# A change to a kernel

A Trainium2 kernel in raw Bass. Each change is traced through the code before it is run; then its result is given, and at the end why.

## The inputs

From the reference program:

~~~python
kernel_name = 'mk_vit_tower_d1_tok_img768_r4_225d26'
~~~

The reference program's inputs, by name, type and shape:

~~~text
x: float32 [64, 3, 224, 224]
L0_tok_W: float32 [192, 768]
L0_tok_b: float32 [192]
L0_tok_ln_w: float32 [192]
L0_tok_ln_b: float32 [192]
L0_attn_Wqkv: float32 [576, 192]
L0_attn_Wproj: float32 [192, 192]
L0_attn_bproj: float32 [192]
L0_attn_s_q: float32 []
L0_attn_s_k: float32 []
L0_attn_s_v: float32 []
L0_attn_s_attn: float32 []
L0_attn_s_after: float32 []
L0_ffn_enc_w: float32 [192, 64]
L0_ffn_enc_b: float32 [64]
L0_ffn_sw_w: float32 [64, 8]
L0_ffn_sw_b: float32 [8]
L0_ffn_w1: float32 [8, 192, 64]
L0_ffn_b1: float32 [8, 64]
L0_ffn_w2: float32 [8, 64, 192]
L0_ffn_b2: float32 [8, 192]
~~~

## The kernel

This version passes the check below. Parts that the changes do not touch are left out, as marked.

~~~python
import numpy as np
import concourse.bass as bass
import concourse.mybir as mybir
from contextlib import ExitStack
IMAGES, PATCH, GRID, EMBED, HEADS, EXPERTS, HIDDEN = 64, 16, 14, 192, 12, 8, 64
SEQ = GRID * GRID
FAN_IN = 3 * PATCH * PATCH
KC = FAN_IN // 128
GI = 4
GROUPS = IMAGES // GI
TOK = GI * SEQ
TT = 112
NT = TOK // TT
HALF = TOK // 2
KEYS = SEQ // 2
DH = EMBED // HEADS
PAIRS = HEADS // 2
SLOTS = GI * PAIRS
LO = EMBED - 128
FF = EXPERTS * HIDDEN
FC = FF // 128
# ... lines 22 to 24 left out
C_IDENT, C_RAMP, C_SEL = 0, TT, TT + EXPERTS
# ... lines 26 to 29 left out
C_ALL = C_EPS + 1
# ... lines 31 to 46 left out
class Group:
    def __init__(self, loop, offset, parity):
        self.loop, self.offset, self.parity = loop, offset, parity
    def count(self, per_group, k):
        return self.loop * per_group + (self.offset * per_group + k)
def stages(loop, offset, parity):
    found = []
    for back in range(3):
        n = offset - back
        there = not isinstance(loop, int) or 0 <= n < GROUPS
        found.append(Group(loop, n, (parity + back) % 2) if there else None)
    return found
# ... lines 59 to 72 stand in the diff
def embeds_of(slot):
    for t, (span, end) in enumerate(zip(EMBED_SPAN, EMBED_END)):
        step = slot - (end + 1 - span)
        if 0 <= step < span:
            return [(t, j) for j in range(KC) if j * span // KC == step]
    return []
def at(slots, slot):
    return [t for t, s in enumerate(slots) if s == slot]
# ... lines 81 to 107 left out
RESID = [15, 16, 17, 21, 22, 28, 29]
JOIN3 = [15, 17, 17, 21, 23, 29, 29]
NORM3 = [16, 18, 18, 22, 25, 30, 30]
# ... lines 111 to 124 stand in the diff
    return 0 if t in PARTS[0] else 1
def vit_tower_kernel(nc, x, tok_w, tok_b, ln_w, ln_b, w_qkv, w_proj, b_proj, s_q, s_k, s_v, s_attn,
                     s_after, enc_w, enc_b, sw_w, sw_b, w1, b1, w2, b2, const, out):
# ... lines 128 to 131 left out
    with ctx:
        def sb(name, shape, dtype):
            return ctx.enter_context(nc.sbuf_tensor(name, shape, dtype))
        def pb(name, shape):
            return ctx.enter_context(nc.psum_tensor(name, shape, f32))
        def sem(name):
            return ctx.enter_context(nc.semaphore(name))
        const_sb = sb("const_sb", [128, C_ALL], f32)
# ... lines 140 to 147 left out
        raw_p_b = sb("raw_p_b", [LO + 1, EMBED], f32)
        raw_24 = sb("raw_24", [24, 2 * EMBED], f32)
        scratch_a = sb("scratch_a", [128, 2 * EMBED], f32)
        scratch_b = sb("scratch_b", [128, 2 * EMBED], f32)
        wq_hi_a = sb("wq_hi_a", [128, 576], f32r)
        wq_lo_a = sb("wq_lo_a", [128, 576], f32r)
        wq_hi_b = sb("wq_hi_b", [128, 576], f32r)
        wq_lo_b = sb("wq_lo_b", [128, 576], f32r)
        w1_hi_a = sb("w1_hi_a", [128, FF], f32r)
# ... lines 157 to 176 stand in the diff
        ident_b = sb("ident_b", [TT, TT], bf16)
        scal = sb("scal", [128, 5], f32)
        rec = sb("rec", [128, 5], f32)
# ... lines 180 to 209 left out
        f_hi = sb("f_hi", [128, 2, TOK], f32r)
        f_lo = sb("f_lo", [128, 2, TOK], f32r)
        f_b = sb("f_b", [128, 2, TOK], f32r)
        f_c = sb("f_c", [LO + EXPERTS, 2, TOK], f32r)
        rows8 = sb("rows8", [128, 3, TOK], i8)
        q_a = sb("q_a", [128, TOK], bf16)
        q_b = sb("q_b", [LO, TOK], bf16)
        k_a = sb("k_a", [128, 2, TOK], bf16)
        k_b = sb("k_b", [LO, 2, TOK], bf16)
        v8 = sb("v8", [KEYS, GI, 2 * EMBED], i8)
        v_pad = sb("v_pad", [KEYS, 2 * GI, PAIRS, 2, 32], bf16)
        relu8 = sb("relu8", [KEYS, 2, 2, 2 * SEQ], u8)
# ... lines 222 to 230 stand in the diff
        expd = sb("expd", [TT, NT, EXPERTS], f32)
        top = sb("top", [TT, NT], f32)
        score = sb("score", [TT, NT, EXPERTS], f32)
        score2 = sb("score2", [TT, NT, EXPERTS], f32)
# ... lines 235 to 238 left out
        one_t = sb("one_t", [128, TOK], bf16)
        hid = sb("hid", [128, FC, TOK], f32)
# ... lines 241 to 246 left out
        proj_ps = pb("proj_ps", [128, 512])
        route_ps = pb("route_ps", [128, 512])
        loaded = [sem(f"loaded{n}") for n in range(4)]
        set_dve = sem("set_dve")
        set_pe = sem("set_pe")
        set_pool = sem("set_pool")
# ... lines 253 to 285 left out
        dve_mv3 = sem("dve_mv3")
        pool_ve3 = sem("pool_ve3")
# ... lines 288 to 295 stand in the diff
        spread_out = sem("spread_out")
        up_made = sem("up_made")
# ... lines 298 to 303 left out
        for s in range(SLOTS):
            TURNS += [(1, t) for t in at(TURN2, s)] + [(2, t) for t in at(TURN3, s)]
            TURNS += [(3, t) for t in at(TURN3, s + SLOTS)]
        class Turns:
            def before(self, groups, n):
                return self.value(groups) + sum(groups[TURNS[m][0] - 1] is not None for m in range(n))
            def value(self, groups):
# ... lines 311 to 315 left out
                for i in range(any_.offset + back):
                    st = stages(0, i, i % 2)
# ... lines 318 to 322 left out
        WIDE += [(s, 3, gelu_out, 8, n + 1) for n, s in enumerate(UP) if n % 2 == 0]
        WIDE += [(s, 3, result, NT, t + 1) for t, s in enumerate(DOWN) if t % 2]
# ... lines 325 to 332 stand in the diff
            users = sorted(users, key=lambda x: x[0])
            assert len({x[0] for x in users}) == len(users)
            back, g = next((n, g) for n, g in enumerate(groups) if g is not None)
            number, loop = g.offset + back, g.loop
            n = [x[0] for x in users].index(slot)
            while True:
                n -= 1
                if n < 0:
                    n, number = len(users) - 1, number - 1
                    groups = stages(loop, number, number % 2)
                    if isinstance(loop, int) and number < 0:
                        return
                _, stage, signal, per_group, k = users[n]
                if groups[stage - 1] is not None:
                    return wait(eng, signal, groups[stage - 1].count(per_group, k))
        block = ctx.enter_context(nc.Block())
        def column(ap, n):
            return ap.rearrange("(a b) -> a b", b=1)
        bias_loads = [(const_sb[:, :], const)]
        bias_loads += [(raw_24[8 * j:8 * j + 8, 0:EMBED], b2) for j in range(3)]
        bias_loads += [(raw_24[:, EMBED:2 * EMBED], tok_b.partition_broadcast(24))]
        embed_loads = [(we[:, :, :], tok_w),
                       (lnw[:, :], ln_w.partition_broadcast(TT)), (lnb[:, :], ln_b.partition_broadcast(TT))]
        attention_loads = [(scal[:, n:n + 1], s.partition_broadcast(128))
                           for n, s in enumerate((s_q, s_k, s_v, s_attn, s_after))]
        attention_loads += [
            (raw_q_a[:, :], w_qkv[0:128, :]),
            (raw_q_b[0:LO, :], w_qkv[128:EMBED, :]), (raw_q_b[LO:128, :], w_qkv[128:EMBED, :]),
            (raw_p_a[:, :], w_proj[0:128, :]), (raw_p_b[0:LO, :], w_proj[128:EMBED, :]),
            (raw_p_b[LO:LO + 1, :], b_proj.rearrange("(a b) -> a b", a=1)),
# ... lines 363 to 375 stand in the diff
                eng.wait_ge(loaded[n], 16 * len(all_loads[n]))
        def is_first(g):
            return isinstance(g.loop, int) and g.offset == 0
        @block.sync
        def _(sync):
            def load_tile(g, t):
                wait(sync, embedded, g.count(NT, t + 1 - NT))
# ... lines 383 to 385 left out
            def load(which, lot):
                for dst, src in lot:
                    sync.dma_start(dst, src).then_inc(loaded[which], 16)
# ... lines 389 to 397 left out
            def body(one, two, three):
                for s in range(SLOTS + 2):
                    if three:
                        for t in at(DOWN, s - 2):
                            sync.wait_ge(result, three.count(NT, t + 1))
                            row = three.loop + three.offset if not isinstance(three.loop, int) else three.offset
                            sync.dma_start(out[row, t], out_sb[:, (three.parity + t) % 2]).then_inc(
                                stored[(three.parity + t) % 2], 16)
                    if one:
                        for t in at(EMBED_END, s - 1):
                            if isinstance(one.loop, int) and one.offset == GROUPS - 1:
# ... lines 409 to 415 stand in the diff
        def _(pe):
            ident = const_sb[0:TT, C_IDENT:C_IDENT + TT]
            def router_product():
                come(pe, 3)
# ... lines 420 to 427 stand in the diff
                for n, (w, a) in enumerate(terms):
                    w, a = w[:, left], a
                    lhs, rhs = (a, w) if moving == "weights" else (w, a)
                    last = pe.matmul(dst, lhs, rhs, start=n == 0, stop=n == 4)
                return last
            def embed(g, t, j):
                dst = embed_ps[0:TT, 0:EMBED]
                if j == 0:
                    pe.wait_ge(x_in[t], g.count(16, 16))
                    wait(pe, act_y, g.count(NT, t))
                pe.matmul(dst, x_sb[:, t, j], we[:, j], start=j == 0, stop=False)
                if j == KC - 1:
                    if is_first(g) and t == 0:
                        pe.wait_ge(set_dve, SET_EMBED)
                    pe.matmul(dst, first24[:, :], rows24[:, 1], start=False, stop=True).then_inc(embedded, 1)
            def turn(groups, n):
# ... lines 444 to 449 left out
                wait(pe, dve_lo, turns.before(groups, n))
                rows = src[:, (g.parity + t) % 2]
                pe.transpose(turn_ps[:, 0:TT], rows[:, 0:128], ident)
                pe.transpose(turn_ps[0:LO, TT:2 * TT], rows[:, 128:EMBED], ident).then_inc(turned, 1)
            def rows(g, m, half):
                tiles = 4 if half == 0 else NT
# ... lines 456 to 462 left out
            def need_split(g, last_turn):
                pe.wait_ge(dve_lo, turns.before(stages(g.loop, g.offset, g.parity), last_turn + 1))
            def values(g, n):
                tiles = 4 if n < 2 else NT
                need_split(g, max(i for i, x in enumerate(TURNS) if x[0] == 1 and x[1] < tiles))
                for c in range(2):
                    cols = slice(n * SEQ + c * KEYS, n * SEQ + (c + 1) * KEYS)
                    last = split_product(wide_ps[0:KEYS, EMBED * c:EMBED * (c + 1)], wq_hi_a, wq_lo_a,
                                         wq_hi_b, wq_lo_b, slice(384, 576), a_hi[:, g.parity, cols],
                                         a_lo[:, g.parity, cols], a_b[:, g.parity, cols], "weights")
                last.then_inc(rows_made, 1)
            def step(groups, g, slot, what):
                empty(pe, WIDE, groups, slot)
                if what[0] == "rows":
                    rows(g, *what[1:])
                else:
                    values(g, what[1])
            def head_rows(pair):
                return ("a", 32 * pair) if pair < 4 else ("b", 32 * (pair - 4))
            def qk(g, u):
# ... lines 483 to 489 left out
                wait(pe, act_relu, g.count(SLOTS, u))
                for c in range(2):
                    for which in range(2):
                        rows = slice(row + 32 * which, row + 32 * which + 32)
                        keys = k[rows, odd, n * SEQ + c * KEYS:n * SEQ + (c + 1) * KEYS]
                        last = pe.matmul(scores_ps[0:KEYS, which, c * SEQ:(c + 1) * SEQ], keys,
                                         q[rows, n * SEQ:(n + 1) * SEQ], start=True, stop=True)
                last.then_inc(qk_made, 1)
            def av_ready(g, k):
                n, group = divmod(k, AVS)
                pe.wait_ge(prob_out, g.count(SLOTS, PAIRS * n + AV_PAIRS[group][-1] + 1))
                if group == 0:
                    pe.wait_ge(v_clip, g.count(GI, n + 1))
                    wait(pe, heads_out, g.count(GI, n))
            def av(g, k):
                n, group = divmod(k, AVS)
                for step in range(4):
                    odd, c = divmod(step, 2)
                    for pair in AV_PAIRS[group]:
# ... lines 509 to 511 left out
                        last = pe.matmul(heads_ps[row:row + 32, col:col + SEQ],
                                         v_pad[:, 2 * n + c, pair, odd],
                                         prob[:, u % RING, pair % 2, c * SEQ:(c + 1) * SEQ].bitcast(f8),
                                         start=step == 0, stop=step == 3)
                last.then_inc(av_made, 1)
            def project(groups, g, t):
                image = (TT * (t + 1) - 1) // SEQ
                pe.wait_ge(heads_clip, g.count(GI, image + 1))
# ... lines 520 to 537 stand in the diff
                    this = max(i for i, x in enumerate(TURNS) if x[0] == 2 and x[1] < tiles)
                    i = g.offset + 1
# ... lines 540 to 555 stand in the diff
                last.then_inc(spread, 1)
            def up(groups, g, n):
                part, m = divmod(n, FC)
                bank, users = (wide_ps, WIDE) if n % 2 == 0 else (route_ps, ROUTED)
                empty(pe, users, groups, UP[n])
                if m == 0:
                    pe.wait_ge(spread_out, g.count(2, part + 1))
                cols, left = part_cols(part), slice(128 * m, 128 * (m + 1))
                dst = bank[:, 0:cols.stop - cols.start]
                terms = [(w1_hi_a, f_hi), (w1_hi_a, f_lo), (w1_lo_a, f_hi), (w1_hi_b, f_b), (w1_lo_b, f_c)]
                for k, (w, a) in enumerate(terms):
                    last = pe.matmul(dst, w[:, left], a[:, g.parity, cols], start=k == 0, stop=k == 4)
                last.then_inc(up_made, 1)
            def down(groups, g, t):
# ... lines 570 to 572 left out
                dst, cols = bank[0:TT, 0:EMBED], slice(TT * t, TT * (t + 1))
                pe.matmul(dst, one_t[:, cols], rows24[:, 0], start=True, stop=False)
                for m in range(FC):
                    last = pe.matmul(dst, hid[:, m, cols], w2_sb[:, m], start=False, stop=m == FC - 1)
                last.then_inc(down_made, 1)
            come(pe, 0, 1)
            def body(*groups):
                one, two, three = groups
                for s in range(SLOTS):
                    if one and is_first(one) and s == min(FIRST_STEPS):
                        pe.wait_ge(set_dve, SET_ATTENTION)
                    if two and is_first(two) and s == ROUTER_PRODUCT:
                        router_product()
                    if two and is_first(two) and s == min(PROJ):
                        pe.wait_ge(set_dve, SET_ALL)
                    for g, late in ((two, 0), (three, SLOTS)):
                        if g:
                            for k in at(AV, s + late):
# ... lines 591 to 593 left out
                    if three and s <= EMBED_END[-1]:
                        for n in at(UP, s):
                            up(groups, three, n)
                    for n, (k, t) in enumerate(TURNS):
                        if k != 1 and TURN3[t] % SLOTS == s:
                            turn(groups, n)
# ... lines 600 to 608 stand in the diff
                    for t, j in work[:1]:
                        embed(one, t, j)
                    if three and s > EMBED_END[-1]:
                        for n in at(UP, s):
                            up(groups, three, n)
                    if three:
                        for part in at(ROUTE, s):
                            route(groups, three, part)
                    if two and s in SECOND_STEPS:
                        step(groups, two, s, SECOND_STEPS[s])
                    if three and s > EMBED_END[-1]:
                        for t in at(DOWN, s):
                            down(groups, three, t)
                    if three:
                        for part in at(SPREAD, s):
                            spread_choice(three, part)
                    for g, late in ((two, 0), (three, SLOTS)):
                        if g:
                            for t in at(PROJ, s + late):
# ... lines 628 to 630 left out
                    for g, late in ((two, 0), (three, SLOTS)):
                        if g:
                            for k in at(AV, s + late):
                                av(g, k)
# ... lines 635 to 641 stand in the diff
            else:
                wait(eng, up_made, g.count(8, -8))
        @block.scalar
        def _(act):
            act.wait_ge(set_pool, 1)
            act.activation(warm[:, :], warm[:, :], ACT.Gelu).then_inc(warmed, 1)
            def embed_evac(g, t):
                act.wait_ge(embedded, g.count(NT, t + 1))
                wait(act, act_n1, g.count(NT, t - 1))
                act.activation(y1[:, (g.parity + t) % 2], embed_ps[0:TT, 0:EMBED],
                               ACT.Copy).then_inc(act_y, 1)
            def norm1(g, t):
                half = (g.parity + t) % 2
                act.wait_ge(dve_nb1, g.count(NT, t + 1))
                wait(act, pool_m1, g.count(NT, t - 1))
                act.activation(n1[:, half], y1[:, half], ACT.Identity,
                               scale=rs1[:, t], bias=nb1[:, t]).then_inc(act_n1, 1)
            def high(groups, n):
# ... lines 660 to 669 left out
                last = act.activation(both[0:LO, g.parity, cols], turn_ps[0:LO, TT:2 * TT], ACT.Copy)
                if k != 1:
                    last = act.activation(f_c[0:LO, g.parity, cols], turn_ps[0:LO, TT:2 * TT], ACT.Copy)
                last.then_inc(act_hi, 1)
            def relu(g, u):
                act.wait_ge(qk_made, g.count(SLOTS, u + 1))
                wait(act, prob_out, g.count(SLOTS, u - 1))
                act.activation(relu8[:, u % 2], scores_ps[0:KEYS, :, 0:2 * SEQ], ACT.Relu,
                               scale=c_prob[0:KEYS, :]).then_inc(act_relu, 1)
            def step_evac(g, what):
                act.wait_ge(rows_made, g.count(EVACS, STEPS.index(what) + 1))
                if what[0] == "rows":
                    m, half = what[1:]
                    wait(act, rows_clip, g.count(6, clips_until(m, half) - 6))
                    act.activation(rows8[:, m, half * HALF:(half + 1) * HALF], wide_ps[:, 0:HALF],
                                   ACT.Identity, scale=inv_rows[:, m:m + 1]).then_inc(rows_out, 1)
                else:
                    n = what[1]
                    wait(act, v_clip, g.count(GI, n + 1 - GI))
                    act.activation(v8[:, n], wide_ps[0:KEYS, 0:2 * EMBED], ACT.Identity,
                                   scale=rec[0:KEYS, 2:3]).then_inc(rows_out, 1)
            def heads_evac(g, n):
                cols = slice(SEQ * n, SEQ * (n + 1))
                act.wait_ge(av_made, g.count(GI * AVS, AVS * (n + 1)))
                wait(act, heads_clip, g.count(GI, n + 1 - GI))
                act.activation(o8_a[:, cols], heads_ps[:, 0:SEQ], ACT.Identity, scale=c_out[:, :])
                act.activation(o8_b[:, cols], heads_ps[0:LO, SEQ:2 * SEQ], ACT.Identity,
                               scale=c_out[0:LO, :]).then_inc(heads_out, 1)
            def gelu(g, n):
# ... lines 699 to 702 left out
                if n == 0:
                    wait(act, down_made, g.count(NT, 0))
                act.activation(hid[:, m, cols], bank[:, 0:cols.stop - cols.start], ACT.Gelu,
                               bias=b1_sb[:, m:m + 1]).then_inc(gelu_out, 1)
            def body(*groups):
                one, two, three = groups
                for s in range(SLOTS):
                    for n, (k, t) in enumerate(TURNS):
                        if k == 1 and TURN2[t] == s:
                            high(groups, n)
                    if two:
                        relu(two, s)
                    if three:
                        for n in at(UP, s):
                            gelu(three, n)
                    if one:
                        for t in at(NORM1, s):
                            norm1(one, t)
                    if one and is_first(one) and s == min(FIRST_STEPS):
                        act.wait_ge(set_dve, SET_ATTENTION)
                    if two and is_first(two) and s == min(PROJ):
                        come(act, 3)
                    for n, (k, t) in enumerate(TURNS):
                        if k != 1 and TURN3[t] % SLOTS == s:
                            high(groups, n)
                    if one:
                        for t in at(EVAC1, s):
                            embed_evac(one, t)
                    if two and s in SECOND_STEPS:
                        step_evac(two, SECOND_STEPS[s])
                    if one and s in FIRST_STEPS:
                        step_evac(one, FIRST_STEPS[s])
                    for g, late in ((two, 0), (three, SLOTS)):
# ... lines 736 to 749 stand in the diff
                pool.tensor_tensor(ve[:, t], mv[:, t, 1:2], const_sb[0:TT, C_EPS:C_EPS + 1],
                                   ALU.add).then_inc(ve_sem, 1)
                pool.wait_ge(ve_sem, g.count(NT, t + 1))
                pool.tensor_tensor(rs[:, t], ve[:, t], const_sb[0:TT, C_HALFNEG:C_HALFNEG + 1],
                                   ALU.pow).then_inc(rs_sem, 1)
# ... lines 755 to 761 stand in the diff
                half = (g.parity + t) % 2
                pool.wait_ge(act_n1, g.count(NT, t + 1))
                pool.tensor_tensor(m1[:, half], n1[:, half], lnw[:, :], ALU.mult).then_inc(pool_m1, 1)
                pool.wait_ge(pool_m1, g.count(NT, t + 1))
                wait(pool, dve_h1, g.count(NT, t + 1 - 2 * NT))
                pool.tensor_tensor(h0[:, g.parity, t], m1[:, half], lnb[:, :], ALU.add).then_inc(pool_h0, 1)
            def body(*groups):
                one, two, three = groups
                for s in range(SLOTS):
                    if three:
                        for t in at(EXP, s):
                            power(three, t)
                    if two and is_first(two) and s == min(PROJ):
                        pool.wait_ge(set_dve, SET_ALL)
                    if one:
                        for t in at(JOIN1, s):
                            rstd(one, t, dve_mv1, mv1, ve1, rs1, pool_ve1, pool_rs1)
                    if one:
                        for t in at(JOIN2, s):
                            rstd(one, t, dve_mv2, mv2, ve2, rs2, pool_ve2, pool_rs2)
                    for g, late in ((two, 0), (three, SLOTS)):
                        if g:
                            for t in at(JOIN3, s + late):
                                rstd(g, t, dve_mv3, mv3, ve3, rs3, pool_ve3, pool_rs3)
# ... lines 786 to 792 stand in the diff
            def setup(ins):
                done[0] += 1
                ins.then_inc(set_dve, 1)
                dve.wait_ge(set_dve, done[0])
            def split_r(hi, lo, src):
                setup(dve.tensor_copy(hi, src))
                setup(dve.tensor_tensor(lo, src[0:lo.shape[0]], hi[0:lo.shape[0]].bitcast(f32), ALU.subtract))
            def split_b(parts, src, rest):
                setup(dve.tensor_copy(parts[0], src))
                setup(dve.tensor_tensor(rest, src, parts[0], ALU.subtract))
                setup(dve.tensor_copy(parts[1], rest))
                setup(dve.tensor_tensor(rest, rest, parts[1], ALU.subtract))
                setup(dve.tensor_copy(parts[2], rest))
            def set_embedding():
# ... lines 807 to 812 left out
                for j in (1, 2):
                    dst = scratch_b[0:24, :] if j == 1 else rows24[0:24].rearrange("p a b -> p (a b)")
# ... lines 815 to 818 left out
            def set_attention():
# ... lines 820 to 822 left out
                setup(dve.memset(wq_lo_b[LO:128, :].bitcast(f32), 0.0))
                setup(dve.reciprocal(rec[:, :], scal[:, :]))
                setup(dve.tensor_copy(inv_rows[:, 0:2], rec[:, 0:2]))
                setup(dve.tensor_copy(inv_rows[0:LO, 2:3], rec[0:LO, 0:1]))
                setup(dve.tensor_copy(inv_rows[LO:128, 2:3], rec[LO:128, 1:2]))
                setup(dve.tensor_scalar(products[:, 0:1], scal[:, 0:1], scal[:, 1:2], DH ** -0.5 / SEQ,
                                        ALU.mult, ALU.mult))
                setup(dve.tensor_scalar(c_prob[:, :], products[:, 0:1], rec[:, 3:4], None, ALU.mult))
                setup(dve.tensor_scalar(products[:, 1:2], scal[:, 3:4], scal[:, 2:3], E4_STEP,
                                        ALU.mult, ALU.mult))
                setup(dve.tensor_scalar(c_out[:, :], products[:, 1:2], rec[:, 4:5], None, ALU.mult))
# ... lines 834 to 845 stand in the diff
                split_r(w1_hi_b[:, :], w1_lo_b[0:LO, :], raw_1_b[:, :])
                setup(dve.tensor_copy(w1_lo_b[LO:LO + EXPERTS, :], const_sb[0:EXPERTS, C_SEL:C_SEL + FF]))
                setup(dve.tensor_copy(ident_b[:, :], const_sb[0:TT, C_IDENT:C_IDENT + TT]))
                setup(dve.tensor_copy(econst[:, :, :].rearrange("p a b -> p (a b)"),
# ... lines 850 to 866 stand in the diff
                dve.bn_stats(st1[:, t], y1[:, half]).then_inc(dve_st1, 1)
            def bias1(g, t):
# ... lines 869 to 871 left out
            def stats(g, t, src, src_sem, st, st_sem):
                dve.wait_ge(src_sem, g.count(NT, t + 1))
                dve.bn_stats(st[:, t], src[:, g.parity, t]).then_inc(st_sem, 1)
            def aggregated(groups, s):
                one, two, three = groups
                found = [(one, t, st1, mv1, dve_st1, dve_mv1) for t in at(JOIN1, s)]
# ... lines 878 to 881 left out
            def norm(groups, g, t, k, src, mv, rs, rs_sem, dst, dst_sem):
                dve.wait_ge(rs_sem, g.count(NT, t + 1))
                wait(dve, turned, before_turn(groups, g, t - 2, k))
# ... lines 885 to 901 left out
            def low(groups, n):
# ... lines 903 to 911 left out
                dve.tensor_tensor(both[LO:128, g.parity, cols], turn_ps[0:LO, TT:2 * TT],
                                  both[0:LO, g.parity, cols].bitcast(f32), ALU.subtract).then_inc(dve_lo, 1)
            def quantise(g, u):
                image, pair = divmod(u - RING, PAIRS)
                wait(dve, av_made, g.count(GI * AVS, AVS * image + 1 + (pair not in AV_PAIRS[0])))
# ... lines 917 to 920 left out
            def clip_rows(g, m, half):
                cols = slice(half * HALF, (half + 1) * HALF)
                dve.wait_ge(rows_out, g.count(EVACS, STEPS.index(("rows", m, half)) + 1))
                wait(dve, qk_made, g.count(SLOTS, (half + 1) * SLOTS // 2 - SLOTS))
                if m == 0:
                    last = dve.tensor_scalar(q_a[:, cols], rows8[:, 0, cols], -4.0, 3.0, ALU.max, ALU.min)
                elif m == 1:
                    for odd in range(2):
                        low_, high_ = bounds(slice(0, 128), odd)
                        last = dve.tensor_scalar(k_a[:, odd, cols], rows8[:, 1, cols], low_, high_,
                                                 ALU.max, ALU.min)
                else:
                    dve.tensor_scalar(q_b[:, cols], rows8[0:LO, 2, cols], -4.0, 3.0, ALU.max, ALU.min)
                    for odd in range(2):
                        low_, high_ = bounds(slice(LO, 128), odd)
                        last = dve.tensor_scalar(k_b[:, odd, cols], rows8[LO:128, 2, cols], low_, high_,
                                                 ALU.max, ALU.min)
                last.then_inc(rows_clip, 1)
            def clip_values(g, n):
                dve.wait_ge(rows_out, g.count(EVACS, STEPS.index(("values", n)) + 1))
                wait(dve, av_made, g.count(GI * AVS, AVS * (n + 1 - GI)))
                flat = v_pad[:, 2 * n:2 * n + 2].rearrange("k c p e d -> k (c p) (e d)")
                for e in range(2):
                    src = v8[:, n].rearrange("k (cp e d) -> k cp e d", e=2, d=DH)[:, :, e]
                    last = dve.tensor_scalar(flat[:, :, 48 * e:48 * e + DH], src, -4.0, 3.0, ALU.max, ALU.min)
                last.then_inc(v_clip, 1)
# ... lines 947 to 951 left out
            def clip_heads(g, n):
                cols = slice(SEQ * n, SEQ * (n + 1))
                dve.wait_ge(heads_out, g.count(GI, n + 1))
                wait(dve, projected, g.count(NT, 0))
                dve.tensor_scalar(o_a[:, cols], o8_a[:, cols], -4.0, 3.0, ALU.max, ALU.min)
                dve.tensor_scalar(o_b[0:LO, cols], o8_b[:, cols], -4.0, 3.0, ALU.max,
                                  ALU.min).then_inc(heads_clip, 1)
            def residual(g, t):
                dve.wait_ge(projected, g.count(NT, t + 1))
                wait(dve, result, g.count(NT, t + 1 - 2 * NT))
# ... lines 962 to 975 stand in the diff
                    ins.then_inc(choose, 1)
                    dve.wait_ge(choose, g.count(CHOICES, count[0]))
# ... lines 978 to 986 stand in the diff
                step(dve.tensor_scalar(score[:, tiles], below[:, tiles], 0.0, None, ALU.is_ge))
                step(dve.tensor_tensor(score2[:, tiles], score[:, tiles],
                                       ramp.broadcast_to([TT, n, EXPERTS]), ALU.mult))
                step(dve.tensor_reduce(best[:, tiles], score2[:, tiles], AX.X, ALU.max))
                step(dve.tensor_tensor(score[:, tiles], score2[:, tiles], wide(best[:, tiles]),
                                       ALU.is_equal))
# ... lines 993 to 999 stand in the diff
                dve.wait_ge(spread, g.count(2, part + 1))
                wait(dve, down_made, g.count(NT, 0))
                dve.tensor_copy(one_t[0:24, cols], route_ps[0:24, 0:width])
                dve.tensor_scalar(f_c[LO:LO + EXPERTS, g.parity, cols], route_ps[0:EXPERTS, 0:width], -1.0,
                                  None, ALU.add).then_inc(spread_out, 1)
            def sum_exp(g, part):
                tiles = slice(PARTS[part][0], PARTS[part][-1] + 1)
                dve.wait_ge(pool_exp, g.count(NT, PARTS[part][-1] + 1))
                dve.tensor_reduce(sume[:, tiles], expd[:, tiles], AX.X, ALU.add).then_inc(dve_sum, 1)
                dve.wait_ge(dve_sum, g.count(4, 2 * part + 1))
                dve.reciprocal(pmax[:, tiles], sume[:, tiles]).then_inc(dve_sum, 1)
            def finish(g, t):
# ... lines 1012 to 1018 left out
                wait(dve, stored[half], value)
                dve.scalar_tensor_tensor(out_sb[:, half], src, pmax[:, t:t + 1], h1[:, g.parity, t],
                                         ALU.mult, ALU.add).then_inc(result, 1)
            def body(*groups):
                one, two, three = groups
                for s in range(SLOTS + 1):
# ... lines 1025 to 1046 left out
                    for n, (g, t, _, _, st_sem, _) in enumerate(joined):
# ... lines 1048 to 1065 left out
                    for g, late in ((two, 0), (three, SLOTS)):
                        if g and s < SLOTS:
                            for n in at(HEADS_EVAC, s + late - 1):
                                clip_heads(g, n)
# ... lines 1070 to 1078 stand in the diff
                        if g and s < SLOTS:
                            for t in at(NORM3, s + late):
                                norm(groups, g, t, 2, h1, mv3, rs3, pool_rs3, xn3, dve_xn3)
# ... lines 1082 to 1088 stand in the diff
           L0_attn_s_q, L0_attn_s_k, L0_attn_s_v, L0_attn_s_attn, L0_attn_s_after, L0_ffn_enc_w,
           L0_ffn_enc_b, L0_ffn_sw_w, L0_ffn_sw_b, L0_ffn_w1, L0_ffn_b1, L0_ffn_w2, L0_ffn_b2):
    import numpy as _np
# ... lines 1092 to 1094 left out
    a = _np.asarray(x).reshape(GROUPS, GI, 3, GRID, PATCH, GRID, PATCH)
    a = a.transpose(0, 1, 3, 5, 2, 4, 6).reshape(GROUPS, NT, TT, KC, 128).transpose(0, 1, 4, 3, 2)
# ... lines 1097 to 1122 left out
~~~

## The check

Each version is built for the chip and then run in the instruction-level simulator with its race detector on. The run must end, and the outputs must be finite and agree with the reference within bounds. A version can fail by a data race, a semaphore race, a deadlock, NaN or inf, wrong values, a read of memory that it has not written, or a refusal by the build. The simulator fills memory that was never written with NaN and refuses most reads of bytes that still belong to an earlier tile. The race detector takes semaphore waits and drains, with what follows from them, as order. Queue order serves between TensorE's matmuls and transposes, except in the row-tile case below; on another engine it does not order a compute instruction's write after an earlier compute instruction's read, whatever the distance. It also counts as data races, when nothing orders them, two engines on one PSUM bank and 32-partition quadrant, reads included; two matmuls from different row tiles of one tiling mode into one bank and quadrant; and two Pool instructions in which different Q7 cores both read or both write the same 16 partitions, the cores being counted from each operand's start partition. A wait on an engine's compute instruction covers its earlier compute instructions. Most reads of SBUF or PSUM bytes last written under another tensor's name are refused, padding included.

## Change 1, to the kernel above

~~~diff
--- before.py
+++ after.py
@@ -59,14 +59,8 @@
 def wait(eng, sem, value):
     if not isinstance(value, int) or value > 0:
         eng.wait_ge(sem, value)
-LOOP_FROM, LOOP_TO = 4, 14
-def passes(eng, body):
-    for i in range(LOOP_FROM):
-        body(*stages(0, i, i % 2))
-    with eng.Fori(LOOP_FROM, LOOP_TO, 2) as i:
-        body(*stages(i, 0, 0))
-        body(*stages(i, 1, 1))
-    for i in range(LOOP_TO, GROUPS + 2):
+def passes(body):
+    for i in range(GROUPS + 2):
         body(*stages(0, i, i % 2))
 EMBED_SPAN = [2, 2, 2, 3, 2, 3, 2]
 EMBED_END = [sum(EMBED_SPAN[:t + 1]) - 1 for t in range(NT)]
@@ -111,14 +105,14 @@
 TURN3 = [18, 20, 22, 24, 26, 30, 32]
 PARTS = [range(0, 4), range(4, NT)]
 ROUTE = [2, 10]
-TURN_LOGITS = [4, 11]
-CHOOSE = [4, 11]
+CHOOSE = [3, 11]
 SPREAD = [5, 12]
 EXP = [4, 5, 6, 7, 12, 13, 14]
 SUMEXP = [8, 17]
 UP = [6, 6, 8, 9, 14, 15, 16, 17]
 DOWN = [10, 11, 12, 13, 18, 19, 22]
-CHOICES = 16
+STEPS_A_CHOICE = 9
+CHOICES = 2 * STEPS_A_CHOICE
 def part_cols(part):
     return slice(TT * PARTS[part][0], TT * (PARTS[part][-1] + 1))
 def part_of(t):
@@ -157,20 +151,18 @@
         w1_lo_a = sb("w1_lo_a", [128, FF], f32r)
         w1_hi_b = sb("w1_hi_b", [128, FF], f32r)
         w1_lo_b = sb("w1_lo_b", [LO + EXPERTS, FF], f32r)
-        wr_hi_a = sb("wr_hi_a", [128, EXPERTS], f32r)
-        wr_lo_a = sb("wr_lo_a", [128, EXPERTS], f32r)
-        wr_hi_b = sb("wr_hi_b", [128, EXPERTS], f32r)
-        wr_lo_b = sb("wr_lo_b", [128, EXPERTS], f32r)
+        wr_a = sb("wr_a", [128, 2, 2 * EXPERTS], f32r)
+        wr_b = sb("wr_b", [128, 2 * EXPERTS], f32r)
         wr_f = sb("wr_f", [128, 2, EXPERTS], f32)
         encw = sb("encw", [HIDDEN, EMBED + LO], f32)
         encb = sb("encb", [HIDDEN, 1], f32)
         sww = sb("sww", [HIDDEN, EXPERTS], f32)
-        swb = sb("swb", [EXPERTS, 1], f32)
-        br = sb("br", [EXPERTS, 1], f32)
+        swb = sb("swb", [TT, EXPERTS], f32)
+        br = sb("br", [TT, EXPERTS], f32)
         w2_sb = sb("w2_sb", [128, FC, EMBED], f32)
         b1_sb = sb("b1_sb", [128, FC], f32)
-        wp_a = sb("wp_a", [128, 3, EMBED], bf16)
-        wp_b = sb("wp_b", [LO + 1, 3, EMBED], bf16)
+        wp_a = sb("wp_a", [128, 2, EMBED], f32r)
+        wp_b = sb("wp_b", [LO + 1, 2, EMBED], f32r)
         rows24 = sb("rows24", [128, 2, EMBED], bf16)
         parts24 = sb("parts24", [24, 3, 2 * EMBED], bf16)
         first24 = sb("first24", [128, TT], bf16)
@@ -222,9 +214,8 @@
         prob = sb("prob", [KEYS, RING, 2, 2 * SEQ], u8)
         o8_a = sb("o8_a", [128, TOK], i8)
         o8_b = sb("o8_b", [LO, TOK], i8)
-        o_a = sb("o_a", [128, TOK], bf16)
-        o_b = sb("o_b", [LO + 1, TOK], bf16)
-        logits_t = sb("logits_t", [128, TOK], f32)
+        o_a = sb("o_a", [128, TOK], f32r)
+        o_b = sb("o_b", [LO + 1, TOK], f32r)
         logit = sb("logit", [TT, NT, EXPERTS], f32)
         below = sb("below", [TT, NT, EXPERTS], f32)
         econst = sb("econst", [TT, NT, EXPERTS], f32)
@@ -288,8 +279,6 @@
         pool_rs3 = sem("pool_rs3")
         dve_xn3 = sem("dve_xn3")
         routed = sem("routed")
-        logits_out = sem("logits_out")
-        logits_turned = sem("logits_turned")
         choose = sem("choose")
         pool_exp = sem("pool_exp")
         spread = sem("spread")
@@ -325,8 +314,7 @@
         PROJECTED = [(s, 2, dve_h1, NT, t + 1) for t, s in enumerate(PROJ) if s < SLOTS]
         PROJECTED += [(s - SLOTS, 3, dve_h1, NT, t + 1) for t, s in enumerate(PROJ) if s >= SLOTS]
         PROJECTED += [(s, 3, result, NT, t + 1) for t, s in enumerate(DOWN) if t % 2 == 0]
-        ROUTED = [(s, 3, logits_out, 2, n + 1) for n, s in enumerate(ROUTE)]
-        ROUTED += [(s, 3, choose, CHOICES, 8 * n + 1) for n, s in enumerate(TURN_LOGITS)]
+        ROUTED = [(s, 3, choose, CHOICES, STEPS_A_CHOICE * n + 1) for n, s in enumerate(ROUTE)]
         ROUTED += [(s, 3, spread_out, 2, n + 1) for n, s in enumerate(SPREAD)]
         ROUTED += [(s, 3, gelu_out, 8, n + 1) for n, s in enumerate(UP) if n % 2]
         def empty(eng, users, groups, slot):
@@ -363,13 +351,13 @@
         ]
         expert_loads = [
             (encw[:, 0:EMBED], enc_w), (encw[:, EMBED:EMBED + LO], enc_w[:, 128:EMBED]),
-            (encb[:, :], column(enc_b, HIDDEN)), (sww[:, :], sw_w), (swb[:, :], column(sw_b, EXPERTS)),
+            (encb[:, :], column(enc_b, HIDDEN)), (sww[:, :], sw_w), (swb[:, :], sw_b.partition_broadcast(TT)),
             (raw_1_a[:, :], w1[0:128, :]),
             (raw_1_b[0:LO, :], w1[128:EMBED, :]), (raw_1_b[LO:128, :], w1[128:EMBED, :]),
             (w2_sb[:, :, :], w2), (b1_sb[:, :], b1),
         ]
         all_loads = [bias_loads, embed_loads, attention_loads, expert_loads]
-        SET_EMBED, SET_ATTENTION, SET_ALL = 10, 23, 52
+        SET_EMBED, SET_ATTENTION, SET_ALL = 10, 23, 48
         ROUTER_PRODUCT, PREPARE_PROJECTION, PREPARE_EXPERTS = 4, 4, 7
         def come(eng, *which):
             for n in which:
@@ -409,7 +397,7 @@
                                 continue
                             nxt = Group(one.loop, one.offset + 1, 1 - one.parity)
                             load_tile(nxt, t)
-            passes(sync, body)
+            passes(body)
             for p in range(2):
                 sync.wait_ge(stored[p], 16 * (GROUPS * NT // 2))
         @block.tensor
@@ -420,8 +408,8 @@
                 pe.matmul(proj_ps[:, 0:EXPERTS], encw[:, 0:128], sww[:, :], start=True, stop=True)
                 pe.matmul(proj_ps[:, EXPERTS:2 * EXPERTS], encw[:, 128:EMBED + LO], sww[:, :],
                           start=True, stop=True)
-                pe.matmul(proj_ps[0:EXPERTS, 2 * EXPERTS:2 * EXPERTS + 1], sww[:, :], encb[:, :],
-                          start=True, stop=True).then_inc(set_pe, 1)
+                pe.matmul(proj_ps[0:TT, 2 * EXPERTS:3 * EXPERTS], encb[:, 0:1].broadcast_to([HIDDEN, TT]),
+                          sww[:, :], start=True, stop=True).then_inc(set_pe, 1)
             def split_product(dst, hi_a, lo_a, hi_b, lo_b, left, right_hi, right_lo, right_b, moving):
                 terms = [(hi_a, right_hi), (hi_a, right_lo), (lo_a, right_hi), (hi_b, right_b),
                          (lo_b, right_b)]
@@ -520,18 +508,20 @@
                 empty(pe, PROJECTED, groups, PROJ[t] % SLOTS)
                 dst = proj_ps[0:TT, 0:EMBED]
                 cols = slice(TT * t, TT * (t + 1))
-                for j in range(3):
+                for j in range(2):
                     pe.matmul(dst, o_a[:, cols], wp_a[:, j], start=j == 0, stop=False)
-                    last = pe.matmul(dst, o_b[:, cols], wp_b[:, j], start=False, stop=j == 2)
+                    last = pe.matmul(dst, o_b[:, cols], wp_b[:, j], start=False, stop=j == 1)
                 last.then_inc(projected, 1)
             def route(groups, g, part):
-                cols = part_cols(part)
                 empty(pe, ROUTED, groups, ROUTE[part])
                 need_split3(g, PARTS[part][-1] + 1)
-                split_product(route_ps[0:EXPERTS, 0:cols.stop - cols.start], wr_hi_a, wr_lo_a, wr_hi_b,
-                              wr_lo_b, slice(0, EXPERTS), f_hi[:, g.parity, cols],
-                              f_lo[:, g.parity, cols], f_b[:, g.parity, cols],
-                              "activations").then_inc(routed, 1)
+                for n, t in enumerate(PARTS[part]):
+                    cols = slice(TT * t, TT * (t + 1))
+                    dst = route_ps[0:TT, 2 * EXPERTS * n:2 * EXPERTS * (n + 1)]
+                    pe.matmul(dst, f_hi[:, g.parity, cols], wr_a[:, 0], start=True, stop=False)
+                    pe.matmul(dst, f_lo[:, g.parity, cols], wr_a[:, 1], start=False, stop=False)
+                    last = pe.matmul(dst, f_b[:, g.parity, cols], wr_b[:, :], start=False, stop=True)
+                last.then_inc(routed, 1)
             def need_split3(g, tiles):
                 this = max([i for i, x in enumerate(TURNS) if x[0] == 3 and x[1] < tiles], default=None)
                 if this is None:
@@ -540,16 +530,8 @@
                 else:
                     i = g.offset + 2
                 pe.wait_ge(dve_lo, turns.before(stages(g.loop, i, i % 2), this + 1))
-            def turn_logits(groups, g, part):
-                empty(pe, ROUTED, groups, TURN_LOGITS[part])
-                for n, t in enumerate(PARTS[part]):
-                    last = pe.matmul(route_ps[0:TT, EXPERTS * n:EXPERTS * (n + 1)],
-                                     logits_t[:, TT * t:TT * (t + 1)],
-                                     const_sb[:, C_IDENT:C_IDENT + EXPERTS],
-                                     start=True, stop=True)
-                last.then_inc(logits_turned, 1)
             def spread_choice(g, part):
-                pe.wait_ge(choose, g.count(CHOICES, 8 * (part + 1)))
+                pe.wait_ge(choose, g.count(CHOICES, STEPS_A_CHOICE * (part + 1)))
                 for n, t in enumerate(PARTS[part]):
                     last = pe.matmul(route_ps[:, TT * n:TT * (n + 1)], onehot3[:, t], ident_b[:, :],
                                      start=True, stop=True)
@@ -600,9 +582,6 @@
                     for n, (k, t) in enumerate(TURNS):
                         if k == 1 and TURN2[t] == s:
                             turn(groups, n)
-                    if three:
-                        for part in at(TURN_LOGITS, s):
-                            turn_logits(groups, three, part)
                     if one and s in FIRST_STEPS:
                         step(groups, one, s, FIRST_STEPS[s])
                     work = embeds_of(s) if one else []
@@ -635,7 +614,7 @@
                     if three and s <= EMBED_END[-1]:
                         for t in at(DOWN, s):
                             down(groups, three, t)
-            passes(pe, body)
+            passes(body)
         def reads_done(eng, g, k):
             if k == 1:
                 wait(eng, rows_made, g.count(EVACS, -EVACS))
@@ -736,14 +715,13 @@
                         if g:
                             for n in at(HEADS_EVAC, s + late):
                                 heads_evac(g, n)
-            passes(act, body)
+            passes(body)
         @block.gpsimd
         def _(pool):
             pool.memset(warm[:, :], 0.0).then_inc(set_pool, 1)
             pool.memset(v_pad[:, :, :, :, :], 0.0).then_inc(set_pool, 1)
             pool.memset(onehot3[:, :, :], 0.0).then_inc(set_pool, 1)
             pool.memset(one_t[:, :], 0.0).then_inc(set_pool, 1)
-            pool.memset(logits_t[:, :], 0.0).then_inc(set_pool, 1)
             come(pool, 0, 1)
             def rstd(g, t, mv_sem, mv, ve, rs, ve_sem, rs_sem):
                 pool.wait_ge(mv_sem, g.count(NT, t + 1))
@@ -755,7 +733,7 @@
             def power(g, t):
                 part = part_of(t)
                 if t == PARTS[part][0]:
-                    pool.wait_ge(choose, g.count(CHOICES, 8 * part + 3))
+                    pool.wait_ge(choose, g.count(CHOICES, STEPS_A_CHOICE * part + 4))
                     wait(pool, dve_sum, g.count(4, 2 * part - 2))
                 pool.tensor_tensor(expd[:, t], econst[:, t], below[:, t], ALU.pow).then_inc(pool_exp, 1)
             def affine(g, t):
@@ -786,7 +764,7 @@
                     if one:
                         for t in at(NORM1, s):
                             affine(one, t)
-            passes(pool, body)
+            passes(body)
         @block.vector
         def _(dve):
             done = [0]
@@ -834,12 +812,12 @@
             def set_projection():
                 setup(dve.tensor_copy(proj_scale[:, :], scal[:, 4:5]))
                 setup(dve.memset(proj_scale[LO:LO + 1, :], 1.0))
-                setup(dve.memset(o_b[LO:LO + 1, :], 1.0))
+                setup(dve.memset(o_b[LO:LO + 1, :].bitcast(f32), 1.0))
                 for parts, src, scale in ((wp_a, raw_p_a, scal[:, 4:5]), (wp_b, raw_p_b, proj_scale[0:LO + 1])):
                     n = src.shape[0]
-                    scaled, rest = scratch_a[0:n, 0:EMBED], scratch_b[0:n, 0:EMBED]
+                    scaled = scratch_a[0:n, 0:EMBED]
                     setup(dve.tensor_scalar(scaled, src[:, :], scale, None, ALU.mult))
-                    split_b([parts[:, j] for j in range(3)], scaled, rest)
+                    split_r(parts[:, 0], parts[:, 1], scaled)
             def set_experts():
                 come(dve, 3)
                 split_r(w1_hi_a[:, :], w1_lo_a[:, :], raw_1_a[:, :])
@@ -850,17 +828,18 @@
                                       const_sb[0:TT, C_E:C_E + 1].broadcast_to([TT, NT * EXPERTS])))
                 dve.wait_ge(set_pe, 1)
                 setup(dve.tensor_copy(wr_f[:, :, :].rearrange("p a b -> p (a b)"), proj_ps[:, 0:2 * EXPERTS]))
-                setup(dve.tensor_scalar(br[:, :], proj_ps[0:EXPERTS, 2 * EXPERTS:2 * EXPERTS + 1], swb[:, :],
-                                        None, ALU.add))
-                split_r(wr_hi_a[:, :], wr_lo_a[:, :], wr_f[:, 0])
-                split_r(wr_hi_b[:, :], wr_lo_b[:, :], wr_f[:, 1])
-                setup(dve.memset(wr_lo_b[LO:128, :].bitcast(f32), 0.0))
+                setup(dve.tensor_tensor(br[:, :], proj_ps[0:TT, 2 * EXPERTS:3 * EXPERTS], swb[:, :], ALU.add))
+                split_r(wr_a[:, 0, 0:EXPERTS], wr_a[:, 0, EXPERTS:2 * EXPERTS], wr_f[:, 0])
+                setup(dve.tensor_copy(wr_a[:, 1, 0:EXPERTS], wr_f[:, 0]))
+                setup(dve.memset(wr_a[:, 1, EXPERTS:2 * EXPERTS].bitcast(f32), 0.0))
+                split_r(wr_b[:, 0:EXPERTS], wr_b[:, EXPERTS:2 * EXPERTS], wr_f[:, 1])
+                setup(dve.memset(wr_b[LO:128, EXPERTS:2 * EXPERTS].bitcast(f32), 0.0))
                 assert done[0] == SET_ALL
             set_embedding()
             assert done[0] == SET_EMBED
             set_attention()
             assert done[0] == SET_ATTENTION
-            dve.wait_ge(set_pool, 5)
+            dve.wait_ge(set_pool, 4)
             def stats1(g, t):
                 half = (g.parity + t) % 2
                 dve.wait_ge(act_y, g.count(NT, t + 1))
@@ -962,14 +941,8 @@
                 dve.tensor_tensor(h1[:, g.parity, t], proj_ps[0:TT, 0:EMBED], h0[:, g.parity, t],
                                   ALU.add).then_inc(dve_h1, 1)
                 stats(g, t, h1, dve_h1, st3, dve_st3)
-            def logits_evac(g, part):
-                cols = part_cols(part)
-                dve.wait_ge(routed, g.count(2, part + 1))
-                wait(dve, logits_turned, g.count(2, part - 1))
-                dve.tensor_scalar(logits_t[0:EXPERTS, cols], route_ps[0:EXPERTS, 0:cols.stop - cols.start],
-                                  br[:, :], None, ALU.add).then_inc(logits_out, 1)
             def choice(g, part):
-                count = [8 * part]
+                count = [STEPS_A_CHOICE * part]
                 n, tiles = len(PARTS[part]), slice(PARTS[part][0], PARTS[part][-1] + 1)
                 def step(ins):
                     count[0] += 1
@@ -978,9 +951,11 @@
                 def wide(ap):
                     return ap.rearrange("p (t e) -> p t e", e=1).broadcast_to([TT, n, EXPERTS])
                 ramp = const_sb[0:TT, C_RAMP:C_RAMP + EXPERTS].rearrange("p (t e) -> p t e", t=1)
-                dve.wait_ge(logits_turned, g.count(2, part + 1))
-                step(dve.tensor_copy(logit[:, tiles].rearrange("p t e -> p (t e)"),
-                                     route_ps[0:TT, 0:n * EXPERTS]))
+                bias = br[:, :].rearrange("p (t e) -> p t e", t=1).broadcast_to([TT, n, EXPERTS])
+                halves = route_ps[0:TT, 0:2 * n * EXPERTS].rearrange("p (t h e) -> p t h e", h=2, e=EXPERTS)
+                dve.wait_ge(routed, g.count(2, part + 1))
+                step(dve.tensor_tensor(logit[:, tiles], halves[:, :, 0], halves[:, :, 1], ALU.add))
+                step(dve.tensor_tensor(logit[:, tiles], logit[:, tiles], bias, ALU.add))
                 step(dve.tensor_reduce(top[:, tiles], logit[:, tiles], AX.X, ALU.max))
                 wait(dve, pool_exp, g.count(NT, PARTS[part][-1] + 1 - NT))
                 step(dve.tensor_tensor(below[:, tiles], logit[:, tiles], wide(top[:, tiles]), ALU.subtract))
@@ -993,7 +968,7 @@
                 wait(dve, spread, g.count(2, part - 1))
                 src = score[:, tiles].rearrange("p t (a e) -> p t a e", a=1).broadcast_to([TT, n, 3, EXPERTS])
                 step(dve.tensor_copy(onehot3[:, tiles, 0:24].rearrange("p t (a e) -> p t a e", a=3), src))
-                assert count[0] == 8 * (part + 1)
+                assert count[0] == STEPS_A_CHOICE * (part + 1)
             def spread_evac(g, part):
                 cols = part_cols(part)
                 width = cols.stop - cols.start
@@ -1070,9 +1045,6 @@
                     if one:
                         for t in at(NORM2, s):
                             norm(groups, one, t, 1, h0, mv2, rs2, pool_rs2, xn2, dve_xn2)
-                    if three:
-                        for part in at(ROUTE, s):
-                            logits_evac(three, part)
                     if one and s - 1 in FIRST_STEPS:
                         clip(one, FIRST_STEPS[s - 1])
                     for g, late in ((two, 0), (three, SLOTS)):
@@ -1082,7 +1054,7 @@
                     for n, (k, t) in enumerate(TURNS):
                         if k == 1 and TURN2[t] == s:
                             low(groups, n)
-            passes(dve, body)
+            passes(body)
 _INS = ["x", "tok_w", "tok_b", "ln_w", "ln_b", "w_qkv", "w_proj", "b_proj", "s_q", "s_k", "s_v", "s_attn",
         "s_after", "enc_w", "enc_b", "sw_w", "sw_b", "w1", "b1", "w2", "b2", "const"]
 def kernel(x, L0_tok_W, L0_tok_b, L0_tok_ln_w, L0_tok_ln_b, L0_attn_Wqkv, L0_attn_Wproj, L0_attn_bproj,
~~~

### Trace

1. Hunks in order.
 - `passes`: the `Fori` goes; 18 unrolled passes. `TURN_LOGITS` goes; `CHOOSE` 4→3; `CHOICES` 16→18.
 - Router weights become `wr_a` [128,2,16] and `wr_b` [128,16]. `swb` and `br` become [112,8]. `wp_a`/`wp_b` become two f32r parts; `o_a`/`o_b` become f32r. `logits_t` and two semaphores go.
 - `ROUTED` loses the logits entries; a `choose` entry takes the route slots. `swb` load is broadcast. `SET_ALL` 52→48.
 - `router_product` forms the bias on 112 partitions; `project` has two terms; `route` writes tokens on partitions; `turn_logits` is removed.
 - Pool loses one memset; `power` waits for step 4; DVE setup is rebuilt; `choice` adds two halves of `route_ps`; `logits_evac` is removed.

2. Unrolling. `stages(0, i, i % 2)` for i = 0..17 gives groups in 0..15 or None. For i = 0 only `one` exists; for i = 9 it gives 9, 8, 7; for i = 17 only `three` = 15. `Group.count` with loop 0 is a plain integer, and `row` takes `three.offset` on the int branch. All engines unroll alike, so the totals agree: `choose` ends at 16·18 = 288.

3. Does `SET_ALL` = 48 match? `set_projection` makes 3 setups, then per part 1 + 2, twice: 9. `set_experts` makes 2 + 2 + 1 + 1 + 1 (the two w1 splits, selector copy, identity, econst), then `wr_f` 1, `br` 1, split 2, copy 1, memset 1, split 2, memset 1: 16. 23 + 9 + 16 = 48. The assert holds. The pool has four memsets and `dve.wait_ge(set_pool, 4)` agrees.

4. Does anything read setup data before it is written? `swb` arrives in `expert_loads`, and `come(dve, 3)` precedes its read. `wr_a[:, 0]` is written in both halves by `split_r`, `wr_a[:, 1]` by a copy and a zero memset, `wr_b` by `split_r` with rows 64..127 of its low half zeroed. `o_b` row 64 is set to 1.0 through a 4-byte view. `pe.wait_ge(set_dve, SET_ALL)` stands before the first projection, and routing is a stage later.

5. Router bias. `encb[:, 0:1].broadcast_to([HIDDEN, TT])` is stationary, 64 rows by 112 columns, against `sww` 64 by 8: the output is [112,8] at columns 16..23 of `proj_ps`. Its `start=True` clears written-bits of the bank, not the data of columns 0..15, and nothing accumulates there afterwards. `set_pe` orders the DVE read, and `br` adds one PSUM and one SBUF input, which is legal.

6. Projection. `o_a` columns (128×112, f32r) meet `wp_a[:, j]` (128×192, f32r), and `o_b` has 65 rows against 65 of `wp_b`. Four matmuls run from `j == 0` to `stop=j == 1`. The clipped integers are small, and hi plus lo carries the weight. `clip_heads` still waits `wait(dve, projected, g.count(NT, 0))`, so the rewrite of `o_a` follows the reads.

7. Space. `o_a` and `o_b` each grow 1568 bytes, `wp_a` and `wp_b` 384 each, router weights 64, biases 56; `logits_t` gives back 3136. The net is +888 bytes. Left-out allocations prevent a total.

8. Route algebra. Tile n of part 0 writes 16 columns at 16n, at most 64 of 512. Each tile's three matmuls finish before the next tile's `start=True`, so the whole-bank bit clear harms no open group. The low eight columns receive f_hi·w_hi + f_lo·w_hi + f_b·wb_hi; the high eight receive f_hi·w_lo + 0 + f_b·wb_lo. The logits are the sum of both halves plus `br`.

9. Is `route_ps` handed over properly without `turn_logits`? Its users sit at slots 2, 5, 6, 9, 10, 12, 15, 17, all distinct, so the assert holds. Route at 2 waits for the `gelu_out` of the previous group's slot 17; route at 10 waits for that of slot 9. `spread_choice` waits `STEPS_A_CHOICE * (part + 1)`, which covers choice step 1, the only DVE read of the routed columns. No two engines meet in the bank.

10. Could the earlier `CHOOSE` slot deadlock? DVE waits in slot 3 for `routed`, issued by PE in slot 2; the removed `logits_evac` already waited for it in DVE slot 2, earlier. Part 1 waits in slot 11 for PE slot 10. Pool waits for 9·part + 4, and step 4 writes `below` (add, bias, max, subtract). The steps total 9, so the count assert closes. `step` waits on `choose` after every instruction, which orders the in-place bias add.

11. Is the new first step of `choice` a legal operand combination? The line is `dve.tensor_tensor(logit[:, tiles], halves[:, :, 0], halves[:, :, 1], ALU.add)`, with `halves = route_ps[0:TT, 0:2 * n * EXPERTS]...`. `route_ps` comes from `pb`, thus `nc.psum_tensor`. Both tensor inputs therefore lie in PSUM; neither is a pointer scalar. The Trainium skill's PSUM page allows a VectorE instruction at most one tensor input from PSUM; with two, the chip reads the second as zeros and reports nothing.

12. The printed code otherwise keeps to that limit: the old line was a `tensor_copy` from `route_ps`, `residual` adds `proj_ps` to `h0`, and `low` subtracts an SBUF operand from `turn_ps`. Step 11's line is new in kind and is emitted for every group and part, so no schedule avoids it.

13. What would follow if the instruction were let through? With the second input as zeros, the f_hi·w_lo and f_b·wb_lo corrections vanish and logits carry only rounded router weights. The values stay finite, but a near-tied token could choose another expert. That would be wrong values rather than NaN. A build that enforces the operand rule stops earlier. Whether the build enforces it is not stated by the Trainium skill.

14. Weighing. Counts, waits, bank handovers and initialisation close. The one fault is the two-PSUM-input `tensor_tensor`, certain on every schedule and breaking a hardware operand rule. A refusal at build time would be met first, with lost low-order router terms second. The forecast is a refused build, with some chance that the simulator simply adds both halves.

Verdict before the run: the build refuses it (chance of passing: 27 in 100).

### Result

The version was refused by the build.

~~~text
AssertionError: tensor_tensor: in0 and in1 cannot both be in PSUM; an instruction reads at most one non-scalar input from PSUM (copy one to SBUF first)
  line 1057, in _: passes(body)
  line 64, in passes: body(*stages(0, i, i % 2))
  line 1034, in body: choice(three, part)
  line 957, in choice: step(dve.tensor_tensor(logit[:, tiles], halves[:, :, 0], halves[:, :, 1], ALU.add))
~~~

## Trying a fix

Step 11 found this fault: `in0` and `in1` in the message are `halves[:, :, 0]` and `halves[:, :, 1]`, both views of `route_ps`, at line 957 of `choice`. Each addition needs one SBUF operand, and the bank's release must then count both reads.

~~~diff
--- before.py
+++ after.py
@@ -315,5 +315,5 @@
         PROJECTED += [(s - SLOTS, 3, dve_h1, NT, t + 1) for t, s in enumerate(PROJ) if s >= SLOTS]
         PROJECTED += [(s, 3, result, NT, t + 1) for t, s in enumerate(DOWN) if t % 2 == 0]
-        ROUTED = [(s, 3, choose, CHOICES, STEPS_A_CHOICE * n + 1) for n, s in enumerate(ROUTE)]
+        ROUTED = [(s, 3, choose, CHOICES, STEPS_A_CHOICE * n + 2) for n, s in enumerate(ROUTE)]
         ROUTED += [(s, 3, spread_out, 2, n + 1) for n, s in enumerate(SPREAD)]
         ROUTED += [(s, 3, gelu_out, 8, n + 1) for n, s in enumerate(UP) if n % 2]
@@ -955,6 +955,6 @@
                 halves = route_ps[0:TT, 0:2 * n * EXPERTS].rearrange("p (t h e) -> p t h e", h=2, e=EXPERTS)
                 dve.wait_ge(routed, g.count(2, part + 1))
-                step(dve.tensor_tensor(logit[:, tiles], halves[:, :, 0], halves[:, :, 1], ALU.add))
-                step(dve.tensor_tensor(logit[:, tiles], logit[:, tiles], bias, ALU.add))
+                step(dve.tensor_tensor(logit[:, tiles], halves[:, :, 0], bias, ALU.add))
+                step(dve.tensor_tensor(logit[:, tiles], halves[:, :, 1], logit[:, tiles], ALU.add))
                 step(dve.tensor_reduce(top[:, tiles], logit[:, tiles], AX.X, ALU.max))
                 wait(dve, pool_exp, g.count(NT, PARTS[part][-1] + 1 - NT))
~~~

Each addition now has one `route_ps` input and one SBUF input, `bias` and then `logit`. The sum keeps its three terms, and only the rounding order differs. Steps stay at 9, so `power` still finds `below` written at step 4, and `ROUTED` releases the bank after step 2. No memory is added. What remains is a fault the refusal hid: a race or altered values in the float32r projection or the new router. The repair itself looks sound. Chance of passing: 82 in 100.

The patched version passed the check.

The run confirms that the reordered adds pass the whole check; the patched version was not run on a chip. The patch cures the fault and gives up no overlap: nine steps stay. The statement "`ROUTED` releases the bank after step 2" is false. No `empty` call reaches that entry, since `spread_choice` follows both routes and waits for all nine steps of its part. That wait was there before the patch and already covers both reads. The `ROUTED` hunk changes no wait.

## Why change 1 failed

The rule is the one on the Trainium skill's PSUM page: a VectorE instruction takes at most one tensor input from PSUM, and the builder asserts it. Before the change, `logits_evac` read `route_ps` as its single tensor input with `br` as a per-partition scalar, and the first step of `choice` was a `tensor_copy`, so neither line could break the rule.

On a chip. The build refuses this version, so no program exists and nothing reaches a chip.

The trace in hindsight. Step 11 decided it, by following both operands back to `pb`. Step 8's "The low eight columns receive f_hi·w_hi + f_lo·w_hi + f_b·wb_hi; the high eight receive f_hi·w_lo + 0 + f_b·wb_lo" agrees with `wr_a` and `wr_b`. Recounted, these hold: step 3's 9 and 16 setups give 48, step 7's net is +888 bytes, and step 10 has nine choice steps. Step 13 left open whether the build enforces the rule; the message settles that. Step 9's "the only DVE read of the routed columns" fits the failing version; the patched version reads them in two steps, which the wait in `spread_choice` also covers.

To carry over. When a change makes a VectorE two-input instruction read a PSUM result directly, trace both tensor inputs to their allocations and require that at most one is in PSUM. If a fix splits the read in two, find the wait that the bank's next user really makes and check that it covers the second read.
